# Rescheduling of the expert-weight preparation (norms, high halves, squares, low halves) across the first eight slot tiles

A Trainium2 kernel in raw Bass, reviewed for correctness before it was run.

## The reference

~~~python
import numpy as np
import jax
import jax.numpy as jnp
def _softmax(x, axis=-1):
    return jax.nn.softmax(x, axis=axis)
def _gelu(x):
    return jax.nn.gelu(x, approximate=True)
def _silu(x):
    return jax.nn.silu(x)
def _sigmoid(x):
    return jax.nn.sigmoid(x)
def _layernorm(x, axis=-1, eps=1e-05):
    m = jnp.mean(x, axis=axis, keepdims=True)
    v = jnp.var(x, axis=axis, keepdims=True)
    return (x - m) / jnp.sqrt(v + eps)
def _scatter_add(tgt, idx, src, axis=0):
    return tgt.at[idx].add(src)
def _segment_sum(src, seg, n):
    return jax.ops.segment_sum(src, seg, n)
kernel_name = 'mk_adaln_d1_jaxref_r8_571bf2'
def setup_inputs(seed: int=0):
    np.random.seed(seed)
    _w = jnp.asarray
    def _L0_attn_setup():
        import jax, jax.numpy as jnp
        import numpy as np
        ROPE_THETA = 10000.0
        def rope(t, rot_dim):
            S = t.shape[-2]
            half = rot_dim // 2
            inv_freq = 1.0 / ROPE_THETA ** (jnp.arange(0, rot_dim, 2, dtype=jnp.float32) / rot_dim)
            freqs = jnp.arange(S, dtype=jnp.float32)[:, None] * inv_freq[None, :]
            freqs = jnp.repeat(freqs, 2, axis=-1)
            cos, sin = (jnp.cos(freqs), jnp.sin(freqs))
            t_rot, t_pass = (t[..., :rot_dim], t[..., rot_dim:])
            x = t_rot.reshape(*t_rot.shape[:-1], half, 2)
            rh = jnp.stack([-x[..., 1], x[..., 0]], axis=-1).reshape(t_rot.shape)
            t_rot = t_rot * cos + rh * sin
            return jnp.concatenate([t_rot, t_pass], axis=-1)
        def feature_map(x):
            norm = jnp.sqrt(jnp.sum(x * x, axis=-1, keepdims=True))
            return x / jnp.maximum(norm, 1e-12)
        key = jax.random.key(seed)
        kx, kwi, kwo = jax.random.split(key, 3)
        B, S, D = (8, 512, 256)
        scale = 0.02
        return {'X': jax.random.normal(kx, (B, S, D), dtype=jnp.float32), 'W_in': jax.random.normal(kwi, (3 * D, D), dtype=jnp.float32) * scale, 'b_in': jnp.zeros((3 * D,), dtype=jnp.float32), 'W_out': jax.random.normal(kwo, (D, D), dtype=jnp.float32) * scale, 'b_out': jnp.zeros((D,), dtype=jnp.float32)}
    _L0_attn_in = _L0_attn_setup()
    def _L0_ffn_setup():
        import jax, jax.numpy as jnp
        import numpy as np
        E = 8
        H = 256
        F = 704
        TOPK = 2
        key = jax.random.key(seed)
        ks = jax.random.split(key, 5)
        std = 0.02
        x = jax.random.normal(ks[0], (4, 256, H), dtype=jnp.float32)
        router_w = jax.random.normal(ks[1], (E, H), dtype=jnp.float32) * std
        Wg = jax.random.normal(ks[2], (E, F, H), dtype=jnp.float32) * std
        Wu = jax.random.normal(ks[3], (E, F, H), dtype=jnp.float32) * std
        Wd = jax.random.normal(ks[4], (E, H, F), dtype=jnp.float32) * std
        return {'x': x, 'router_w': router_w, 'Wg': Wg, 'Wu': Wu, 'Wd': Wd}
    _L0_ffn_in = _L0_ffn_setup()
    _L0_c = _w((lambda *s: np.random.randn(*s).astype(np.float32) * 0.05)(4, 256))
    _L0_wmod = _w((lambda *s: np.random.randn(*s).astype(np.float32) * 0.05)(256, 6 * 256) * 256 ** (-0.5))
    _d = {'L0_attn_X': _L0_attn_in['X'], 'L0_attn_W_in': _L0_attn_in['W_in'], 'L0_attn_b_in': _L0_attn_in['b_in'], 'L0_attn_W_out': _L0_attn_in['W_out'], 'L0_attn_b_out': _L0_attn_in['b_out'], 'L0_ffn_router_w': _L0_ffn_in['router_w'], 'L0_ffn_Wg': _L0_ffn_in['Wg'], 'L0_ffn_Wu': _L0_ffn_in['Wu'], 'L0_ffn_Wd': _L0_ffn_in['Wd'], 'L0_c': _L0_c, 'L0_wmod': _L0_wmod}
    _x0 = _d['L0_attn_X']
    _d['L0_attn_X'] = jax.random.normal(jax.random.fold_in(jax.random.key(seed), 1), (4, 256, 256), dtype=_x0.dtype)
    del _x0
    return _d
def reference(L0_attn_X, L0_attn_W_in, L0_attn_b_in, L0_attn_W_out, L0_attn_b_out, L0_ffn_router_w, L0_ffn_Wg, L0_ffn_Wu, L0_ffn_Wd, L0_c, L0_wmod):
    def _L0_attn_ref(X, W_in, b_in, W_out, b_out):
        import jax, jax.numpy as jnp
        import numpy as np
        ROPE_THETA = 10000.0
        def rope(t, rot_dim):
            S = t.shape[-2]
            half = rot_dim // 2
            inv_freq = 1.0 / ROPE_THETA ** (jnp.arange(0, rot_dim, 2, dtype=jnp.float32) / rot_dim)
            freqs = jnp.arange(S, dtype=jnp.float32)[:, None] * inv_freq[None, :]
            freqs = jnp.repeat(freqs, 2, axis=-1)
            cos, sin = (jnp.cos(freqs), jnp.sin(freqs))
            t_rot, t_pass = (t[..., :rot_dim], t[..., rot_dim:])
            x = t_rot.reshape(*t_rot.shape[:-1], half, 2)
            rh = jnp.stack([-x[..., 1], x[..., 0]], axis=-1).reshape(t_rot.shape)
            t_rot = t_rot * cos + rh * sin
            return jnp.concatenate([t_rot, t_pass], axis=-1)
        def feature_map(x):
            norm = jnp.sqrt(jnp.sum(x * x, axis=-1, keepdims=True))
            return x / jnp.maximum(norm, 1e-12)
        D = X.shape[-1]
        QKV = jnp.einsum('bsd,ed->bse', X, W_in) + b_in
        Q, K, V = jnp.split(QKV, 3, axis=-1)
        rot_dim = D // 2
        Q = rope(Q, rot_dim)
        K = rope(K, rot_dim)
        A = jnp.sum(feature_map(K) * V, axis=-2)
        Y = A[:, None, :] * Q
        Y = jnp.einsum('bsd,ed->bse', Y, W_out) + b_out
        return Y + X
    def _L0_ffn_ref(x, router_w, Wg, Wu, Wd):
        import jax, jax.numpy as jnp
        import numpy as np
        E = 8
        H = 256
        F = 704
        TOPK = 2
        orig_shape = x.shape
        xt = x.reshape(-1, orig_shape[-1])
        logits = xt @ router_w.T
        probs = jax.nn.softmax(logits, axis=-1)
        topk_w, topk_idx = jax.lax.top_k(probs, TOPK)
        topk_w = topk_w / jnp.sum(topk_w, axis=-1, keepdims=True)
        onehot = jax.nn.one_hot(topk_idx, E, dtype=topk_w.dtype)
        comb = jnp.einsum('tk,tke->te', topk_w, onehot)
        out = jnp.zeros_like(xt)
        for e in range(E):
            gate = jax.nn.silu(xt @ Wg[e].T)
            up = xt @ Wu[e].T
            out = out + gate * up @ Wd[e].T * comb[:, e:e + 1]
        return out.reshape(orig_shape)
    x = L0_attn_X
    mod = (_silu(L0_c) @ L0_wmod).reshape(L0_c.shape[0], 6, 1, -1)
    sa, ca, ga, sb, cb, gb = (mod[:, 0], mod[:, 1], mod[:, 2], mod[:, 3], mod[:, 4], mod[:, 5])
    ga = (2 * (ga >= 0) - 1) * jnp.maximum(jnp.abs(ga), 0.25)
    gb = (2 * (gb >= 0) - 1) * jnp.maximum(jnp.abs(gb), 0.25)
    h = _layernorm(x, axis=-1) * (1 + ca) + sa
    x = x + ga * _L0_attn_ref(h, L0_attn_W_in, L0_attn_b_in, L0_attn_W_out, L0_attn_b_out)
    h = _layernorm(x, axis=-1) * (1 + cb) + sb
    x = x + gb * _L0_ffn_ref(h, L0_ffn_router_w, L0_ffn_Wg, L0_ffn_Wu, L0_ffn_Wd)
    return x
_drawn_inputs = setup_inputs
def setup_inputs(seed=0):
    import zlib
    import numpy as np
    out = dict(_drawn_inputs(seed))
    spreads = {'L0_attn_b_in': (0.0, 0.66), 'L0_attn_b_out': (0.0, 0.348)}
    factors = {'L0_attn_W_in': 3.551,
     'L0_attn_W_out': 3.371,
     'L0_ffn_router_w': 8.0,
     'L0_ffn_Wg': 8.0,
     'L0_ffn_Wu': 8.0,
     'L0_ffn_Wd': 8.0}
    for name, (base, spread) in spreads.items():
        noise = np.random.default_rng([zlib.crc32(name.encode()), seed]).standard_normal(out[name].shape)
        drawn = base * np.exp(spread * noise) if base else spread * noise
        out[name] = jnp.asarray(drawn.astype(out[name].dtype))
    for name, factor in factors.items():
        out[name] = (out[name] * factor).astype(out[name].dtype)
    return out
~~~

## The kernel before

This version passed the check below.

Parts that the change does not touch are left out, as marked.

~~~python
from contextlib import ExitStack
import numpy as np
import concourse.bass as bass
from concourse import mybir
ALU = mybir.AluOpType
ACT = mybir.ActivationFunctionType
AX = mybir.AxisListType
F32 = mybir.dt.float32
U32 = mybir.dt.uint32
I32 = mybir.dt.int32
F16 = mybir.dt.float16
BF16 = mybir.dt.bfloat16
P = 128
B, S, D = 4, 256, 256
E, F = 8, 704
TOKENS = B * S
TT = TOKENS // P
TB = S // P
DC = D // P
FC = (F + P - 1) // P
LAST_FROM = F - P
SLOT_TILES = (2 * TOKENS + E * (P - 1)) // P
NT = 24
GATE = D
UNSCALE, UNSCALE_UP, BACK = 2 * D, 2 * D + 1, 2 * D + 2
ROW_ALL = 2 * D + 3
PIECE = 256
PIECES = [min(PIECE, F - PIECE * n) for n in range((F + PIECE - 1) // PIECE)]
# ... lines 29 to 31 left out
UNIT_COLS = max(W1_MAT, W2_EXP)
MODS = 6
SHIFT_A, SCALE_A, GATE_A, SHIFT_B, SCALE_B, GATE_B = range(MODS)
STAGED = 5
LEAST = 1e-30
EPS = 1e-5
TINY = 1e-24
GATE_MIN = 0.25
ROW_NORM = 2.0 ** 14
ACT_MAX = 61440.0
NORMED_MAX = float(np.sqrt(D))
INVERSE_ROOT = 190.37 * 2.0 ** 23
WEIGHT_UP = 2.0 ** 14
UNROLL = 4
TURNS = (SLOT_TILES - 1) // UNROLL
PEELED_LAST = range(1 + TURNS * UNROLL, SLOT_TILES)
PAIRS = 2 * TT
PLACES = 4
C_ID, C_TRI, C_ONE = 0, P, 2 * P
C_PART = 3 * P
C_REV = 4 * P
C_STEP = C_REV + E
C_TILE = C_STEP + 8
C_TOKEN = C_TILE + NT + 1
C_LOW = C_TOKEN + PAIRS
C_COLS = C_LOW + P
S_BQ, S_BSWAP = 0, 2
S_ROUTER = 3
S_COLS = S_ROUTER + DC * E
W_UNSCALE, W_UP, W_BACK, W_SCALE, W_SCALE2, W_INVERSE, W_UNSCALE2, W_COLS = 0, 1, 2, 3, 5, 6, 8, 9
W1_OF, W2_OF = 0, 1
PREPARED = [(0, W1_OF), (1, W1_OF), (0, W2_OF), (2, W1_OF), (1, W2_OF), (3, W1_OF), (2, W2_OF), (4, W1_OF),
            (3, W2_OF), (5, W1_OF), (4, W2_OF), (6, W1_OF), (5, W2_OF), (7, W1_OF), (6, W2_OF), (7, W2_OF)]
UNITS = [(e, m) for e, of in PREPARED for m in ((0, 1) if of == W1_OF else (2,))]
NTH = {prep: n for n, prep in enumerate(PREPARED)}
UNIT = {unit: n for n, unit in enumerate(UNITS)}
# ... lines 68 to 103 left out
def layer(nc, X, W_in, b_kv, b_out, W_out, small_d, w1_d, w2_d, cond, wmod,
          keep_d, rot_feature_d, rot_token_d, out):
    ctx = ExitStack()
    with ctx:
        def sb(name, cols, dt=F32, parts=P):
            return ctx.enter_context(nc.sbuf_tensor(name, [parts, cols], dt))
        def sem(name):
            return ctx.enter_context(nc.semaphore(name))
        rows_d = nc.dram_tensor("token_rows", (TOKENS, ROW_ALL), F32, kind="Internal").ap()
        modrow_d = nc.dram_tensor("mod_rows", (B, 4 * D + 3), F32, kind="Internal").ap()
        bank = [ctx.enter_context(nc.psum_tensor(f"bank{i}", [P, 512], F32)) for i in range(8)]
# ... lines 115 to 202 left out
        NR = TT * E
# ... lines 204 to 233 left out
            w = buf.shape[1] // ring
            return buf[:, (b % ring) * w:(b % ring + 1) * w]
        def kv_at(b, t):
            return of_batch(kv, b, 2)[:, t * 2 * D:(t + 1) * 2 * D]
        def tok(b):
            return slice(b * TB, (b + 1) * TB)
        def rows_of(b):
            return rows1[:, b % 2 * TB * D:(b % 2 + 1) * TB * D]
        def row_at(b, t):
            return rows_of(b)[:, t * D:(t + 1) * D]
        def unit_out(buf1, buf2, e, m, part):
            if m == 2:
                at = (2 * e + part) * W2_EXP
                return buf2[:, at:at + W2_EXP]
            at = (2 * e + part) * W1_EXP + m * W1_MAT
            return buf1[:, at:at + W1_MAT]
        def unit_cols(m):
            return W2_EXP if m == 2 else W1_MAT
        def units_of(e, of):
            return [(e, 0), (e, 1)] if of == W1_OF else [(e, 2)]
        def scale_of(e, m):
            c = W_COLS * e + (W_SCALE2 if m == 2 else W_SCALE + m)
            return w_scale[:, c:c + 1]
        W1_pairs = W1_16.rearrange("p (x m c f) -> p x m c f", m=2, c=DC, f=F)
        names = """const_in small_in cond_in rotf_in rott_in win_in wout_in bkv_in bout_in modrow_out modb_in ga_in gates_out
            half_ok veps_ok veps2_ok ident_ok cond_ok modA_done modA_ok modrow_done raw_ok plus_ok modB_done modB_ok modrow_ok dchain
            stat_ok rstd_ok xn_ok t_done hT_ok kv_done q_done kvsb_ok
            ksq_ok kchain kvp_ok kinv_ok q0_ok qr_ok q1_ok a_done asum_ok wA_ok y_done gated_ok x2_ok stat2_ok
            rstd2_ok xn2_ok th_done h2T_ok r_done hrow_ok row_hi_ok row_lo_ok x2_out
            expo_ok sub_ok sel_ok sums_ok cnt_done tile_ok tokens_ok place_ok table_done source_ok dest_ok wt_ok wt_done weights_ok
            sumsq_ok norm_done wscale_ok hi_ok lo_ok
            gu_done sig_ok act_ok xt_done slot_ok slot_weight_ok unscale_ok at_done act_hi_ok act_lo_ok down_done y_ok""".split()
        s = {n: sem(n) for n in names}
        x_in = [sem(f"x_in{b}") for b in range(B)]
        staged_in = [sem(f"staged_in{r}") for r in range(STAGED)]
        xs_in = [sem(f"xs_in{r}") for r in range(4)]
        rows_out = [sem(f"rows_out{r}") for r in range(2)]
        y_out = [sem(f"y_out{r}") for r in range(2)]
        wmod_in = [sem(f"wmod_in{n}") for n in range(3)]
        def wait_places(eng, e, of):
            if e == 3 and of == W2_OF:
                eng.wait_ge(s["modB_done"], 1)
                eng.wait_ge(s["modrow_ok"], 1)
                eng.wait_ge(s["y_done"], B)
            if e == 4:
                eng.wait_ge(s["modB_done"], 1)
                eng.wait_ge(s["q_done"], B)
                eng.wait_ge(s["kvsb_ok"], B * TB)
                eng.wait_ge(s["kvp_ok"], B * TB)
                eng.wait_ge(s["qr_ok"], B)
                eng.wait_ge(s["y_done"], B)
                eng.wait_ge(s["modrow_out"], 16)
            if e == 6:
                eng.wait_ge(s["hrow_ok"], B)
                eng.wait_ge(s["x2_ok"], B)
                eng.wait_ge(s["cnt_done"], 1)
                eng.wait_ge(s["wt_done"], 1)
        def turns(eng, step):
            for j in range(1 + 2 * UNROLL):
                step(0, j)
            with eng.Fori(2, TURNS) as i:
                for c in range(1, 1 + UNROLL):
                    step(i, c)
            for j in PEELED_LAST:
                step(0, j)
        def at_tile(table, i, c):
            return table.get(c, []) if isinstance(i, int) and i == 0 else []
        def last(i, c):
            return isinstance(i, int) and c == SLOT_TILES - 1
        TILE_NORM = {1: [(3, W2_OF)], 2: [(5, W1_OF), (4, W2_OF)], 4: [(6, W1_OF), (5, W2_OF)], 6: [(7, W1_OF), (6, W2_OF)],
                     7: [(7, W2_OF)]}
        TILE_HIGH = {0: [(4, 1)], 1: [(3, 2)], 2: [(5, 0), (5, 1)], 4: [(6, 0), (6, 1)], 6: [(7, 0), (7, 1)], 7: [(7, 2)]}
        TILE_SQUARES = {0: [(3, 2)], 1: [(5, 1)], 3: [(6, 0), (6, 1)], 5: [(7, 0), (7, 1)]}
        TILE_HIGH_END = {2: [(4, 2)], 4: [(5, 2)], 6: [(6, 2)]}
        TILE_SQUARES_END = {0: [(5, 0)], 1: [(4, 2)], 3: [(5, 2)], 5: [(6, 2)], 6: [(7, 2)]}
        TILE_LOW = {0: [(4, 0)], 3: [(4, 2)], 5: [(5, 2)], 6: [(7, 0)], 7: [(6, 2), (7, 2)]}
        TILE_LOW_END = {0: [(4, 1)], 1: [(3, 2)], 2: [(5, 0), (5, 1)], 4: [(6, 0), (6, 1)], 6: [(7, 1)]}
        block = ctx.enter_context(nc.Block())
        @block.sync
        def _(sp):
            def load_x(b):
                sp.dma_start(v3(of_batch(x, b), TB), X[b].rearrange("(t p) d -> p t d", p=P)).then_inc(x_in[b], 16)
            def load_wmod(n):
                sp.dma_start(wmod_sb[:, n * DC * 2 * D:(n + 1) * DC * 2 * D],
                             wmod[:, n * DC * 2 * D:(n + 1) * DC * 2 * D]).then_inc(wmod_in[n], 16)
            load_x(0)
            sp.dma_start(keep[:], keep_d).then_inc(s["const_in"], 16)
            load_x(1)
            load_wmod(1)
            load_wmod(2)
            sp.dma_start(bias_kv, b_kv.rearrange("(a n) -> a n", a=1).to_broadcast([P, 2 * D])).then_inc(s["bkv_in"], 16)
            sp.dma_start(rot_token, rot_token_d).then_inc(s["rott_in"], 16)
            sp.dma_start(rot_feature, rot_feature_d).then_inc(s["rotf_in"], 16)
            load_x(2)
            load_x(3)
            sp.dma_start(out_row, b_out).then_inc(s["bout_in"], 16)
            sp.dma_start(w_outT, W_out).then_inc(s["wout_in"], 16)
            def load(n):
                e, m = UNITS[n]
                if n >= STAGED:
                    sp.wait_ge(s["lo_ok"], n - STAGED + 1)
                src = w2_d[e] if m == 2 else w1_d[e, :, m * W1_MAT:(m + 1) * W1_MAT]
                sp.dma_start(staged[n % STAGED][:, 0:unit_cols(m)], src).then_inc(staged_in[n % STAGED], 16)
            for n in range(STAGED):
                load(n)
            sp.wait_ge(s["modrow_ok"], 1)
            sp.dma_start(modrow_d, modrow).then_inc(s["modrow_out"], 16)
            sp.wait_ge(s["modrow_out"], 16)
            for b in range(B):
                sp.dma_start(of_batch(ga_b, b), modrow_d[b:b + 1, 0:D].to_broadcast([P, D])).then_inc(s["ga_in"], 16)
            for b in range(B):
                sp.dma_start(of_batch(mod_b, b), modrow_d[b:b + 1, D:3 * D].to_broadcast([P, 2 * D])).then_inc(s["modb_in"], 16)
            for b in range(B):
                sp.dma_start(rows_d[b * S:(b + 1) * S, GATE:], modrow_d[b:b + 1, 3 * D:].to_broadcast([S, D + 3])).then_inc(s["gates_out"], 16)
            def store_x2(b):
                sp.wait_ge(s["x2_ok"], b + 1)
                sp.dma_start(out[b * S:(b + 1) * S].rearrange("(t p) d -> p t d", p=P),
                             v3(of_batch(x, b), TB)).then_inc(s["x2_out"], 16)
            def store_rows(b):
                sp.wait_ge(s["row_lo_ok"], TB * (b + 1))
                sp.dma_start(rows_d[b * S:(b + 1) * S, 0:D].rearrange("(t p) n -> p t n", p=P), v3(rows_of(b), TB)).then_inc(rows_out[b % 2], 16)
            load(5)
            store_x2(0)
            load(6)
            load(7)
            store_x2(1)
            load(8)
            load(9)
            load(10)
            store_x2(2)
            load(11)
            store_rows(0)
            store_x2(3)
            store_rows(1)
            load(12)
            store_rows(2)
            store_rows(3)
            for n in range(13, len(UNITS)):
                load(n)
            sp.wait_ge(s["gates_out"], 16 * B)
            sp.wait_ge(s["x2_out"], 16 * B)
            for r in range(2):
                sp.wait_ge(y_out[r], 16 * len(range(r, SLOT_TILES, 2)))
        @block.tensor
        def _(pe):
            def norm(e, of):
                n = NTH[e, of]
                pe.wait_ge(s["sumsq_ok"], UNIT[units_of(e, of)[-1]] + 1)
                if n:
                    pe.wait_ge(s["wscale_ok"], n)
                else:
                    pe.wait_ge(s["const_in"], 16)
                to, at, count = (bank[0][:, 0:2], 3 * e, 2) if of == W1_OF else (bank[0][:, 2:3], 3 * e + 2, 1)
                pe.matmul(to, keep[:, C_ONE:C_ONE + P], sumsq[:, at:at + count], start=True, stop=True).then_inc(s["norm_done"], 1)
            def mod_columns(ms, done):
# ... lines 389 to 513 left out
            turn_x(2)
            norm(0, W1_OF)
            queries(1)
            y_of_q(0)
            keys_values(2, 0)
            keys_values(2, 1)
            norm(1, W1_OF)
            attention_sum(1)
            y_of_h(1)
            norm(0, W2_OF)
            queries(2)
            turn_x(3)
            y_of_q(1)
            keys_values(3, 0)
            keys_values(3, 1)
            norm(2, W1_OF)
            attention_sum(2)
            y_of_h(2)
            norm(1, W2_OF)
            turn_x2(0)
            queries(3)
# ... lines 535 to 541 left out
            turn_x2(2)
            norm(3, W1_OF)
            router(2)
            turn_x2(3)
            norm(2, W2_OF)
            router(3)
            pe.wait_ge(s["sel_ok"], 1)
# ... lines 549 to 551 left out
            pe.matmul(count_p, keep[:, C_PART:C_PART + P], tiles_sum[3][:, SUM0 + NR - E:SUM0 + NR],
                      start=True, stop=True).then_inc(s["cnt_done"], 1)
            pe.wait_ge(s["tokens_ok"], 1)
            for i in range(PAIRS):
                pe.wait_ge(s["place_ok"], i // PLACES + 1)
                mm = pe.matmul(table_p, one_hot_place[:, i * P:(i + 1) * P], token_tile[:, i * (NT + 1):(i + 1) * (NT + 1)],
                               start=(i == 0), stop=(i == PAIRS - 1))
            mm.then_inc(s["table_done"], 1)
            norm(4, W1_OF)
            pe.wait_ge(s["wt_ok"], 2)
            for i in range(PAIRS):
                mm = pe.matmul(weights_p, one_hot_place[:, i * P:(i + 1) * P], weight_tile[:, i * 2 * NT:(i + 1) * 2 * NT],
                               start=(i == 0), stop=(i == PAIRS - 1))
            mm.then_inc(s["wt_done"], 1)
            def turn_slots(i, c):
                pe.wait_ge(xs_in[c % 4], 16 * (i + c // 4) + 16)
                if not (isinstance(i, int) and 4 * i + c < 1):
                    pe.wait_ge(s["slot_ok"], 4 * i + c)
                else:
                    pe.wait_ge(s["ident_ok"], 1)
                rows16 = xs[c % 4][:, 0:D].bitcast(F16)
                for k in range(4):
                    mm = pe.transpose(slots_p[:, k * P:(k + 1) * P], rows16[:, k * P:(k + 1) * P], ident16[:])
                mm.then_inc(s["xt_done"], 1)
            def gate_up(i, c):
                e = pe.value_load(tile_ei[0:1, bass.ds(4 * i + c, 1)], min_val=0, max_val=E - 1)
                pe.wait_ge(s["slot_ok"], 4 * i + c + 1)
                terms = [(half, kc, part) for kc in range(DC) for half, part in ((slot_hi, 0), (slot_hi, 1), (slot_lo, 0))]
                for n, w in enumerate(PIECES):
                    for k, (half, kc, part) in enumerate(terms):
                        mm = pe.matmul(bank[2 + n][:, 0:2 * w], half[:, kc * P:(kc + 1) * P],
                                       W1_pairs[:, bass.ds(e * 2 + part, 1), :, kc, n * PIECE:n * PIECE + w],
                                       start=(k == 0), stop=(k == len(terms) - 1))
                    mm.then_inc(s["gu_done"], 1)
            def turn_act(i, c):
                pe.wait_ge(s["act_ok"], len(PIECES) * (4 * i + c + 1))
                for fc in range(FC):
                    at = min(fc * P, LAST_FROM)
                    bk, col = (bank[5], fc * P) if fc < 4 else (bank[6], (fc - 4) * P)
                    mm = pe.transpose(bk[:, col:col + P], act[:, at:at + P], keep[:, C_ID:C_ID + P])
                    if fc == 3:
                        mm.then_inc(s["at_done"], 1)
                mm.then_inc(s["at_done"], 1)
            def down(i, c):
                e = pe.value_load(tile_ei[0:1, bass.ds(4 * i + c, 1)], min_val=0, max_val=E - 1)
                if isinstance(i, int) and i == 0 and c < E:
                    pe.wait_ge(s["lo_ok"], max(UNIT[k, 2] for k in range(c + 1)) + 1)
                pe.wait_ge(s["act_lo_ok"], 2 * (4 * i + c + 1))
                if not (isinstance(i, int) and 4 * i + c < 1):
                    pe.wait_ge(s["y_ok"], 4 * i + c)
                terms = [(a, fc, part) for a, part in ((act_hi, 0), (act_hi, 1), (act_lo, 0)) for fc in range(FC)]
                for k, (a, fc, part) in enumerate(terms):
                    mm = pe.matmul(bank[7][:, 0:D], a[:, fc * P:(fc + 1) * P],
                                   W2_16[:, bass.ds(e * 2 * W2_EXP + part * W2_EXP + fc * D, D)],
                                   start=(k == 0), stop=(k == len(terms) - 1))
                mm.then_inc(s["down_done"], 1)
            turn_slots(0, 0)
            pe.wait_ge(s["tile_ok"], 1)
            def tile_step(i, c):
                if isinstance(i, int) and i == 0 and c < E:
                    pe.wait_ge(s["lo_ok"], max(UNIT[k, 1] for k in range(c + 1)) + 1)
                gate_up(i, c)
                if not last(i, c):
                    turn_slots(i, c + 1)
                for prep in at_tile(TILE_NORM, i, c):
                    norm(*prep)
                if c >= 1:
                    down(i, c - 1)
                turn_act(i, c)
            turns(pe, tile_step)
            down(0, SLOT_TILES - 1)
        @block.scalar
        def _(sc):
            sc.dma_start(cond_raw[:], cond).then_inc(s["cond_in"], 16)
            sc.dma_start(wmod_sb[:, 0:DC * 2 * D], wmod[:, 0:DC * 2 * D]).then_inc(wmod_in[0], 16)
            sc.dma_start(w_inT, W_in).then_inc(s["win_in"], 16)
            sc.dma_start(small[:], small_d).then_inc(s["small_in"], 16)
            sc.wait_ge(s["cond_in"], 16)
            sc.activation(condT[:], cond_raw[:], ACT.Silu).then_inc(s["cond_ok"], 1)
            sc.wait_ge(s["const_in"], 16)
            sc.activation(ident16[:], keep[:, C_ID:C_ID + P], ACT.Copy).then_inc(s["ident_ok"], 1)
            def squares(e, m):
                n = UNIT[e, m]
                if m != 1:
                    wait_places(sc, e, W2_OF if m == 2 else W1_OF)
                sc.wait_ge(staged_in[n % STAGED], 16 * (n // STAGED + 1))
                sc.activation(unit_out(W1_b16, W2_b16, e, m, 0), staged[n % STAGED][:, 0:unit_cols(m)], ACT.Square,
                              accum_out=sumsq[:, 3 * e + m:3 * e + m + 1]).then_inc(s["sumsq_ok"], 1)
            def high(e, m):
                n = UNIT[e, m]
                sc.wait_ge(s["wscale_ok"], NTH[e, W2_OF if m == 2 else W1_OF] + 1)
                sc.activation(unit_out(W1_16, W2_16, e, m, 0), staged[n % STAGED][:, 0:unit_cols(m)], ACT.Identity,
                              scale=scale_of(e, m)).then_inc(s["hi_ok"], 1)
            def modulated(b):
                sc.wait_ge(s["t_done"], b + 1)
                for dc in range(DC):
                    sc.activation(hT[:, dc * TOKENS + b * S:dc * TOKENS + (b + 1) * S],
                                  bank[2][:, dc * S:(dc + 1) * S], ACT.Identity,
                                  scale=modcol(SCALE_A, dc, b), bias=modcol(SHIFT_A, dc, b)).then_inc(s["hT_ok"], 1)
            def key_squares(b, t):
                sc.wait_ge(s["kvsb_ok"], b * TB + t + 1)
                j = b * TB + t
                if j >= 2:
                    sc.wait_ge(s["ksq_ok"], j - 1)
                sc.activation(sink[j % 2][:], kv_at(b, t)[:, 0:D], ACT.Square, accum_out=ksq[:, j:j + 1]).then_inc(s["ksq_ok"], 1)
            def query_pass(b):
                sc.wait_ge(s["q_done"], b + 1)
                if b == 0:
                    sc.wait_ge(s["small_in"], 16)
                if b >= 2:
                    sc.wait_ge(s["y_done"], b - 1)
                sc.activation(of_batch(qT, b, 2)[:, S:2 * S], bank[6][:, 0:S], ACT.Identity,
                              bias=small[:, S_BQ + 1:S_BQ + 2]).then_inc(s["q1_ok"], 1)
            def weighted_out(b):
                sc.wait_ge(s["a_done"], b + 1)
                sc.activation(attn_sum[:, b * DC:(b + 1) * DC], attn_p, ACT.Copy).then_inc(s["asum_ok"], 1)
                sc.wait_ge(s["asum_ok"], b + 1)
                if b >= 2:
                    sc.wait_ge(s["y_done"], b - 1)
                elif b == 0:
                    sc.wait_ge(s["wout_in"], 16)
                for dc in range(DC):
                    sc.activation(of_batch(wA, b, 2)[:, dc * D:(dc + 1) * D], w_outT[:, dc * D:(dc + 1) * D], ACT.Identity,
                                  scale=attn_sum[:, b * DC + dc:b * DC + dc + 1]).then_inc(s["wA_ok"], 1)
            def modulated2(b):
                sc.wait_ge(s["th_done"], b + 1)
                if b:
                    sc.wait_ge(s["r_done"], b)
                for dc in range(DC):
                    sc.activation(h2T[:, dc * S:(dc + 1) * S], bank[1][:, dc * S:(dc + 1) * S], ACT.Identity,
                                  scale=modcol(SCALE_B, dc, b), bias=modcol(SHIFT_B, dc, b)).then_inc(s["h2T_ok"], 1)
            def row_high(b):
                sc.wait_ge(s["hrow_ok"], b + 1)
                if b >= 2:
                    sc.wait_ge(rows_out[b % 2], 16)
                for t in range(TB):
                    sc.activation(row_at(b, t)[:, 0:D // 2].bitcast(F16), xn2[b][:, t * D:(t + 1) * D],
                                  ACT.Copy).then_inc(s["row_hi_ok"], 1)
            def raw_rows(n):
# ... lines 691 to 753 left out
            def tile_step(i, c):
# ... lines 755 to 759 left out
                if not last(i, c):
                    slots_out(i, c + 1)
                for unit in at_tile(TILE_HIGH, i, c):
                    high(*unit)
                for unit in at_tile(TILE_SQUARES, i, c):
                    squares(*unit)
                sc.wait_ge(s["at_done"], 2 * (4 * i + c) + 1)
                sc.activation(act_hi[:, 0:4 * P], bank[5][:], ACT.Copy).then_inc(s["act_hi_ok"], 1)
                sc.wait_ge(s["at_done"], 2 * (4 * i + c) + 2)
                sc.activation(act_hi[:, 4 * P:6 * P], bank[6][:, 0:2 * P], ACT.Copy).then_inc(s["act_hi_ok"], 1)
                for unit in at_tile(TILE_HIGH_END, i, c):
                    high(*unit)
                for unit in at_tile(TILE_SQUARES_END, i, c):
                    squares(*unit)
            slots_out(0, 0)
# ... lines 775 to 781 left out
        def _(ve):
            links = [0]
            def link(ins):
                links[0] += 1
                ins.then_inc(s["dchain"], 1)
                ve.wait_ge(s["dchain"], links[0])
            def power_scale(e, of):
                ve.wait_ge(s["norm_done"], NTH[e, of] + 1)
                at = W_COLS * e
                if of == W1_OF:
                    bits = bank[0][:, 0:2].bitcast(I32)
                    unscale2, scale2 = w_scale_bits[:, at + W_UNSCALE:at + W_UNSCALE + 2], w_scale_bits[:, at + W_SCALE:at + W_SCALE + 2]
# ... lines 794 to 928 left out
            keys_values(1, 1)
            power_scale(0, W1_OF)
            queries(1)
            low(0, 0)
# ... lines 933 to 935 left out
            keys_values(2, 1)
            power_scale(1, W1_OF)
            low(0, 1)
            second_normed(0)
            power_scale(0, W2_OF)
            low(1, 0)
            queries(2)
# ... lines 943 to 946 left out
            keys_values(3, 1)
            power_scale(2, W1_OF)
            low(1, 1)
            power_scale(1, W2_OF)
            low(0, 2)
            queries(3)
# ... lines 953 to 961 left out
            second_normed(3)
            power_scale(3, W1_OF)
            low(1, 2)
            power_scale(2, W2_OF)
            ve.tensor_scalar(pad_row[:], keep[:, C_TOKEN:C_TOKEN + 1], float(TOKENS), None, ALU.add)
            ve.wait_ge(s["kvp_ok"], B * TB)
# ... lines 968 to 1005 left out
            link(ve.tensor_reduce(slot[:], v3(picked, PAIRS), AX.X, ALU.add))
            ve.wait_ge(s["y_done"], B)
            ve.wait_ge(s["wA_ok"], DC * B)
            before = v3(at_or_before, PAIRS)
            link(ve.tensor_tensor(before, bc_mid(keep[:, C_TILE:C_TILE + NT + 1], PAIRS), bc_last(slot[:], NT + 1), ALU.is_le))
            link(ve.tensor_reduce(slot_tile[:], before, AX.X, ALU.add))
            ve.tensor_tensor(slot_low[:], slot[:], slot_tile[:], ALU.subtract).then_inc(s["dchain"], 1)
            links[0] += 1
            ve.tensor_tensor(v3(token_tile, PAIRS), before, bc_last(keep[:, C_TOKEN:C_TOKEN + PAIRS], NT + 1),
                             ALU.mult).then_inc(s["tokens_ok"], 1)
            ve.wait_ge(s["dchain"], links[0])
            for i in range(0, PAIRS, PLACES):
                ve.tensor_tensor(v3(one_hot_place[:, i * P:(i + PLACES) * P], PLACES), bc_mid(keep[:, C_LOW:C_LOW + P], PLACES),
                                 bc_last(slot_low[:, i:i + PLACES], P), ALU.is_equal).then_inc(s["place_ok"], 1)
            link(ve.tensor_tensor(v3(til, NT), bc_mid(incl, NT), bc_last(keep[:, C_TILE:C_TILE + NT], E), ALU.is_le))
            link(ve.tensor_reduce(tile_e[:], v3(til, NT), AX.X, ALU.add))
            ve.tensor_scalar(tile_ei[:], tile_e[:], float(E - 1), None, ALU.min).then_inc(s["tile_ok"], 1)
            ve.wait_ge(s["table_done"], 1)
            link(ve.tensor_copy(table[:, 0:NT + 1], table_p))
            link(ve.tensor_tensor(filled[:], table[:, 0:NT], table[:, 1:NT + 1], ALU.subtract))
            ve.tensor_scalar(source_i[:], filled[:], -1.0, 0.0, ALU.add, ALU.max).then_inc(s["source_ok"], 1)
            link(ve.tensor_scalar(nobody[:], filled[:], 0.5, pad_row[:, 0:1], ALU.is_lt, ALU.mult))
            link(ve.tensor_tensor(nobody[:], nobody[:], filled[:], ALU.add))
            ve.tensor_scalar(dest_i[:], nobody[:], -1.0, None, ALU.add).then_inc(s["dest_ok"], 1)
            ve.wait_ge(s["expo_ok"], 1)
            link(ve.tensor_tensor(v3(picked, 2), v3(choice, 2), bc_mid(expo, 2), ALU.mult))
            link(ve.tensor_reduce(weight[:], v3(picked, PAIRS), AX.X, ALU.add))
            link(ve.tensor_tensor(weight_sum[:], weight[:, 0:TT], weight[:, TT:PAIRS], ALU.add))
            link(ve.reciprocal(weight_sum[:], weight_sum[:]))
            link(ve.scalar_tensor_tensor(v3(weight[:], 2), v3(weight[:], 2), WEIGHT_UP, bc_mid(weight_sum[:], 2), ALU.mult, ALU.mult))
            link(ve.tensor_copy(weight16[0][:], weight[:]))
            ve.wait_ge(s["hrow_ok"], B)
            ve.tensor_tensor(v3(one_hot_tile, PAIRS), before[:, :, 0:NT], before[:, :, 1:NT + 1], ALU.subtract)
            link(ve.tensor_tensor(weight16[1][:], weight[:], weight16[0][:], ALU.subtract))
            for n in range(2):
                ve.tensor_tensor(v3(weight_tile, PAIRS)[:, :, n * NT:(n + 1) * NT], v3(one_hot_tile, PAIRS),
                                 bc_last(weight16[n][:], NT), ALU.mult).then_inc(s["wt_ok"], 1)
            power_scale(4, W1_OF)
            ve.wait_ge(s["wt_done"], 1)
            link(ve.tensor_copy(weights_of[:, NT:3 * NT], weights_p))
            ve.tensor_tensor(weights_of[:, 0:NT], weights_of[:, NT:2 * NT], weights_of[:, 2 * NT:3 * NT],
                             ALU.add).then_inc(s["weights_ok"], 1)
            low(3, 0)
            low(3, 1)
            low(2, 2)
            def mult_pieces(i, c):
                for n, w in enumerate(PIECES):
                    ve.wait_ge(s["sig_ok"], len(PIECES) * (4 * i + c) + n + 1)
                    ve.scalar_tensor_tensor(act[:, n * PIECE:n * PIECE + w], bank[2 + n][:, w:2 * w],
                                            unscale[c % 2][:, 1:2], sig[:, n * PIECE:n * PIECE + w],
                                            ALU.mult, ALU.mult).then_inc(s["act_ok"], 1)
            def result(i, c, r):
                ve.wait_ge(s["down_done"], 4 * i + c + 1)
                ve.wait_ge(s["slot_weight_ok"], 4 * i + c + 1)
                if not (isinstance(i, int) and 4 * i + c < 2):
                    ve.wait_ge(y_out[r], 16 * (2 * i + c // 2))
                ve.scalar_tensor_tensor(y_sb[r], bank[7][:, 0:D], slot_weight[c % 4][:, 1:2], xs[c % 4][:, GATE:GATE + D],
                                        ALU.mult, ALU.mult).then_inc(s["y_ok"], 1)
            def tile_step(i, c):
                mult_pieces(i, c)
                for prep in at_tile(TILE_NORM, i, c):
                    power_scale(*prep)
                for unit in at_tile(TILE_LOW, i, c):
                    low(*unit)
                if c >= 1:
                    result(i, c - 1, (c - 1) % 2)
                for h, (bk, cols) in enumerate(((bank[5][:], slice(0, 4 * P)), (bank[6][:, 0:2 * P], slice(4 * P, 6 * P)))):
                    ve.wait_ge(s["act_hi_ok"], 2 * (4 * i + c) + h + 1)
                    ve.tensor_tensor(act_lo[:, cols], bk, act_hi[:, cols], ALU.subtract).then_inc(s["act_lo_ok"], 1)
                for unit in at_tile(TILE_LOW_END, i, c):
                    low(*unit)
            turns(ve, tile_step)
            result(0, SLOT_TILES - 1, (SLOT_TILES - 1) % 2)
        @block.gpsimd
        def _(po):
            klinks = [0]
            po.memset(half_neg[:], -0.5).then_inc(s["half_ok"], 1)
            po.wait_ge(s["half_ok"], 1)
            def klink(ins):
                klinks[0] += 1
                ins.then_inc(s["kchain"], 1)
                po.wait_ge(s["kchain"], klinks[0])
            def two(ap):
                return ap.rearrange("p (i two) -> p i two", two=2)
            def keys(b, t):
                if b == 0:
                    po.wait_ge(s["rott_in"], 16)
                if b >= 2:
                    po.wait_ge(s["a_done"], b - 1)
                j = b * TB + t
                po.wait_ge(s["kvsb_ok"], j + 1)
                here = kv_at(b, t)
                k1, turned = here[:, 0:P], ksw[:, t * P:(t + 1) * P]
                klink(po.tensor_tensor(two(turned), two(k1)[:, :, ::-1], two(rot_token[:, (2 + t) * P:(3 + t) * P]), ALU.mult))
                po.wait_ge(s["ksq_ok"], j + 1)
                klink(po.tensor_tensor(k1, k1, rot_token[:, t * P:(t + 1) * P], ALU.mult))
                klink(po.tensor_tensor(k1, k1, turned, ALU.add))
                c = (b % 2 * TB + t) * D
                po.tensor_tensor(kvp[:, c:c + D], here[:, 0:D], here[:, D:2 * D], ALU.mult).then_inc(s["kvp_ok"], 1)
            def first_root(b):
                po.wait_ge(s["veps_ok"], b + 1)
                po.tensor_tensor(rstd[:, tok(b)], var_eps[:, tok(b)], half_neg[:, 0:TB], ALU.pow).then_inc(s["rstd_ok"], 1)
            def second_root(b):
                po.wait_ge(s["veps2_ok"], b + 1)
                po.tensor_tensor(rstd2[:, tok(b)], var_eps2[:, tok(b)], half_neg[:, 0:TB], ALU.pow).then_inc(s["rstd2_ok"], 1)
            def key_inverse(b):
                po.wait_ge(s["ksq_ok"], TB * (b + 1))
                klink(po.tensor_scalar(ksq[:, tok(b)], ksq[:, tok(b)], TINY, None, ALU.max))
                po.tensor_tensor(kinv[:, tok(b)], ksq[:, tok(b)], half_neg[:, 0:TB], ALU.pow).then_inc(s["kinv_ok"], 1)
            def queries(b):
                po.wait_ge(s["q0_ok"], 2 * (b + 1))
                q = of_batch(qT, b, 2)[:, 0:S]
                po.tensor_tensor(q, q, qsin, ALU.add).then_inc(s["qr_ok"], 1)
            def rows(b):
                if b == 0:
                    po.wait_ge(s["modb_in"], 16 * B)
                po.wait_ge(s["th_done"], b + 1)
                h, m = v3(xn2[b][:], TB), of_batch(mod_b, b)
                klink(po.tensor_tensor(h, h, bc_mid(m[:, D:2 * D], TB), ALU.mult))
                po.tensor_tensor(h, h, bc_mid(m[:, 0:D], TB), ALU.add).then_inc(s["hrow_ok"], 1)
            first_root(0)
            first_root(1)
            first_root(2)
            first_root(3)
            keys(0, 0)
            keys(0, 1)
            key_inverse(0)
            queries(0)
            keys(1, 0)
            keys(1, 1)
            key_inverse(1)
            queries(1)
            keys(2, 0)
            second_root(0)
            keys(2, 1)
            key_inverse(2)
            queries(2)
            second_root(1)
            keys(3, 0)
# ... lines 1145 to 1190 left out
_ORDER = ["L0_attn_X", "L0_attn_W_in", "L0_attn_b_in", "L0_attn_W_out", "L0_attn_b_out", "L0_ffn_router_w",
          "L0_ffn_Wg", "L0_ffn_Wu", "L0_ffn_Wd", "L0_c", "L0_wmod"]
def kernel(**inputs):
# ... lines 1194 to 1200 left out
    args = [nc.dram_tensor(f"in_{n}", a.shape, F32, kind="ExternalInput").ap() for n, a in arrays.items()]
    out = nc.dram_tensor("out", (TOKENS + P, D), F32, kind="ExternalOutput").ap()
# ... lines 1203 to 1206 left out
~~~

## The change

The weights of experts 3 to 7 are still being split into high and low 16-bit halves while the first slot tiles run. The change spreads this work more evenly: usually one norm per tile, with squares and high halves spread out likewise and the low halves mostly placed at the end of VectorE's tile step. A new table, `TILE_NORM_END`, places the last norm after the activations of tile 7 have been transposed. The order of units on each engine stays that of `PREPARED`, so the counting semaphores keep their meaning.

~~~diff
--- before.py
+++ after.py
@@ -299,16 +299,19 @@
         def at_tile(table, i, c):
             return table.get(c, []) if isinstance(i, int) and i == 0 else []
         def last(i, c):
             return isinstance(i, int) and c == SLOT_TILES - 1
-        TILE_NORM = {1: [(3, W2_OF)], 2: [(5, W1_OF), (4, W2_OF)], 4: [(6, W1_OF), (5, W2_OF)], 6: [(7, W1_OF), (6, W2_OF)],
-                     7: [(7, W2_OF)]}
-        TILE_HIGH = {0: [(4, 1)], 1: [(3, 2)], 2: [(5, 0), (5, 1)], 4: [(6, 0), (6, 1)], 6: [(7, 0), (7, 1)], 7: [(7, 2)]}
-        TILE_SQUARES = {0: [(3, 2)], 1: [(5, 1)], 3: [(6, 0), (6, 1)], 5: [(7, 0), (7, 1)]}
-        TILE_HIGH_END = {2: [(4, 2)], 4: [(5, 2)], 6: [(6, 2)]}
-        TILE_SQUARES_END = {0: [(5, 0)], 1: [(4, 2)], 3: [(5, 2)], 5: [(6, 2)], 6: [(7, 2)]}
-        TILE_LOW = {0: [(4, 0)], 3: [(4, 2)], 5: [(5, 2)], 6: [(7, 0)], 7: [(6, 2), (7, 2)]}
-        TILE_LOW_END = {0: [(4, 1)], 1: [(3, 2)], 2: [(5, 0), (5, 1)], 4: [(6, 0), (6, 1)], 6: [(7, 1)]}
+        TILE_NORM = {1: [(3, W2_OF)], 2: [(5, W1_OF)], 3: [(4, W2_OF)], 4: [(6, W1_OF)], 5: [(5, W2_OF)], 6: [(7, W1_OF)],
+                     7: [(6, W2_OF)]}
+        TILE_NORM_END = {7: [(7, W2_OF)]}
+        TILE_HIGH = {0: [(4, 1)], 1: [(3, 2)], 2: [(5, 0), (5, 1)], 3: [(4, 2)], 4: [(6, 0), (6, 1)], 5: [(5, 2)],
+                     6: [(7, 0), (7, 1)], 7: [(6, 2)]}
+        TILE_SQUARES = {0: [(3, 2)], 1: [(5, 1)], 3: [(6, 1)], 5: [(7, 1)]}
+        TILE_HIGH_END = {7: [(7, 2)]}
+        TILE_SQUARES_END = {0: [(5, 0)], 1: [(4, 2)], 2: [(6, 0)], 3: [(5, 2)], 4: [(7, 0)], 5: [(6, 2)], 6: [(7, 2)]}
+        TILE_LOW = {0: [(4, 0)]}
+        TILE_LOW_END = {0: [(4, 1)], 1: [(3, 2)], 2: [(5, 0), (5, 1)], 3: [(4, 2)], 4: [(6, 0), (6, 1)], 5: [(5, 2)],
+                        6: [(7, 0), (7, 1)], 7: [(6, 2), (7, 2)]}
         block = ctx.enter_context(nc.Block())
         @block.sync
         def _(sp):
             def load_x(b):
@@ -617,8 +620,10 @@
                     norm(*prep)
                 if c >= 1:
                     down(i, c - 1)
                 turn_act(i, c)
+                for prep in at_tile(TILE_NORM_END, i, c):
+                    norm(*prep)
             turns(pe, tile_step)
             down(0, SLOT_TILES - 1)
         @block.scalar
         def _(sc):
@@ -1071,8 +1076,10 @@
                     result(i, c - 1, (c - 1) % 2)
                 for h, (bk, cols) in enumerate(((bank[5][:], slice(0, 4 * P)), (bank[6][:, 0:2 * P], slice(4 * P, 6 * P)))):
                     ve.wait_ge(s["act_hi_ok"], 2 * (4 * i + c) + h + 1)
                     ve.tensor_tensor(act_lo[:, cols], bk, act_hi[:, cols], ALU.subtract).then_inc(s["act_lo_ok"], 1)
+                for prep in at_tile(TILE_NORM_END, i, c):
+                    power_scale(*prep)
                 for unit in at_tile(TILE_LOW_END, i, c):
                     low(*unit)
             turns(ve, tile_step)
             result(0, SLOT_TILES - 1, (SLOT_TILES - 1) % 2)
~~~

## The check

The check is the build for the chip, then a run in the instruction-level simulator with its race detector on. The run must end, and the outputs must be finite and agree with the reference within bounds. The ways it can end:

A. it passes
B. a data race: two accesses to the same memory (SBUF, PSUM or DRAM) that nothing orders, a PSUM bank conflict among them
C. a semaphore race: a wait that different increments can meet, or an increment or clear that is not ordered with a wait and can change what the wait sees
D. deadlock or hang: instructions wait on each other for ever, whether the build finds the cycle, the simulator stops, or the run times out
E. NaN or inf turns up in an output or on the way
F. wrong values: finite, but they differ from the reference by more than the check allows
G. a read of memory that was never written or still holds another tile's data, or an access out of bounds
H. the build refuses the kernel: no space, an operand or instruction that the hardware rules do not allow, or a check of the builder such as low-precision accumulation
I. the chip stops the program with an error

## The review, before the run

**Order of units.** `UNITS` gives (4,0)=11, (4,1)=12, (3,2)=13, (5,0)=14, (5,1)=15, (4,2)=16, (6,0)=17, (6,1)=18, (5,2)=19, (7,0)=20, (7,1)=21, (6,2)=22, (7,2)=23. Each engine must issue in this order, because `sumsq_ok`, `hi_ok`, `lo_ok` and `wscale_ok` are plain counts.
- New squares run 13, 14, …, 23 in order.
- New highs run 12, …, 23 in order.
- New lows run 11, …, 23 in order.
- Norms run 8, …, 15 in order, on both PE and VectorE.
- No unit is dropped or repeated.

**Staging ring.** `load(n)` waits for `lo_ok` ≥ n−4. The tightest squares:
- (6,0) at the end of tile 2 needs low 12, done at the end of tile 0.
- (7,0) at the end of tile 4 needs low 15, done at the end of tile 2.
- (7,1) in tile 5 needs low 16, done at the end of tile 3.
- (7,2) at the end of tile 6 needs low 18, done at the end of tile 4.

All are met. `wait_places` for expert 6 asks only for counts reached before the tile loop.

**Norms and scales.** Each norm has its squares in an earlier tile. It waits for the previous `wscale_ok` before it rewrites `bank[0]`. ScalarE's `high` waits for `wscale_ok`, and VectorE posts that in the same tile before `result`. No new PSUM conflict is visible, and the arithmetic is unchanged.

**Low halves against the matmuls.** This is the riskiest part. PE in tile c waits for `UNIT[k, 1]` before `gate_up`. It then calls `down(i, c - 1)`, which waits for `lo_ok` ≥ `max(UNIT[k, 2] for k in range(c + 1)) + 1` with its own c. VectorE in tile c runs `mult_pieces`, `power_scale`, the `TILE_LOW` units, `result(i, c - 1)`, the `act_lo` subtractions, `TILE_NORM_END`, and then the `TILE_LOW_END` units. `result(c-1)` waits for `down_done`, so a low that `down(c-1)` needs must be issued before `result` in tile c.
- Tile 4, `down(3)`: needs low 13, at the end of tile 1. Safe.
- Tile 5: `gate_up` needs 15 (end of tile 2) and `down(4)` needs 16 (end of tile 3). Safe.
- Tile 6: `gate_up` needs 18 (end of tile 4) and `down(5)` needs 19 (end of tile 5). Safe.
- Tile 7: `gate_up` needs 21 (end of tile 6). Safe.
- Tile 7, `down(6)`: waits for `lo_ok` ≥ 22+1 = 23. Lows 0 to 21 give 22. Unit (6,2) is now in `TILE_LOW_END[7]`, after `result(0, 6, 0)`.

**Tile 7 traced.** `turns` unrolls j = 0…8 with i = 0, so the guard `i == 0 and c < E` holds for `down(0, 6)`.
- PE issues `gate_up(7)`, `turn_slots(8)` and `norm(6, W2_OF)`, then stops in `down(0, 6)` at `lo_ok` ≥ 23 with the count at 22.
- VectorE finishes `mult_pieces(7)` and `power_scale(6, W2_OF)`. It finds no `TILE_LOW[7]` and enters `result(0, 6, 0)`, where `ve.wait_ge(s["down_done"], 4 * i + c + 1)` asks for 7 while the count is 6.
- The low that would raise `lo_ok` to 23 lies behind that wait, and the `down` that would raise `down_done` to 7 lies behind PE's wait.
- ScalarE can run `high(6, 2)`, but then waits for `at_done` ≥ 15, which needs `turn_act(7)`, behind `down(6)`.
- SP has issued all its loads and waits for `y_out`.

The waits form a cycle that no engine breaks. The old table held `7: [(6, 2), (7, 2)]` in `TILE_LOW`, ahead of `result`, which closed this gap.

Least trusted place: `TILE_LOW_END[7]` holding (6, 2). The body of `low` is not shown, but one `lo_ok` per unit follows from the waits in `load` and `down`.

Chances: A 3%, B 1%, C 1%, D 93%, E 0%, F 1%, G 0.5%, H 0.5%, I 0%.

Forecast: D.

## The result

The version deadlocked.

~~~text
DeadlockException: Deadlock detected!
simulate(): machine quiescent with 8 timeline(s) still parked — deadlock:
  core 0 I-141: parked on SemWait { wait: SyncWait { sync_type: semaphore, id: 204, ant_name: Some("y_out0"), wait_mode: sem_ge_imm, wait_value: Some(192), wait_reg: None }, receive_overhead_ns: 0 }
  core 0 I-2058: parked on SemWait { wait: SyncWait { sync_type: semaphore, id: 176, ant_name: Some("lo_ok"), wait_mode: sem_ge_imm, wait_value: Some(23), wait_reg: None }, receive_overhead_ns: 12 }
  core 0 I-4201: parked on SemWait { wait: SyncWait { sync_type: semaphore, id: 184, ant_name: Some("at_done"), wait_mode: sem_ge_imm, wait_value: Some(15), wait_reg: None }, receive_overhead_ns: 8 }
  core 0 I-4203: parked on DeviceAcquire { device: Engine { engine: Activation, component: WAIT_STAGE }, role: OTHER, parts: DeviceParts { mask: 65535, mode: 0 } }
  core 0 I-4205: parked on DeviceAcquire { device: Engine { engine: Activation, component: WAIT_STAGE }, role: OTHER, parts: DeviceParts { mask: 65535, mode: 0 } }
  core 0 I-4207: parked on DeviceAcquire { device: Engine { engine: Activation, component: WAIT_STAGE }, role: OTHER, parts: DeviceParts { mask: 65535, mode: 0 } }
  core 0 I-4967: parked on SemWait { wait: SyncWait { sync_type: semaphore, id: 187, ant_name: Some("down_done"), wait_mode: sem_ge_imm, wait_value: Some(7), wait_reg: None }, receive_overhead_ns: 11 }
  core 0 I-5555: parked on SemWait { wait: SyncWait { sync_type: semaphore, id: 188, ant_name: Some("y_ok"), wait_mode: sem_ge_imm, wait_value: Some(7), wait_reg: None }, receive_overhead_ns: 8 }
  Core 0: PE waits for DVE, DVE waits for PE.
  The program has branches, so an instruction said to be still to come may never run.
  Core 0: PE is stuck at I-2058 (EventSemaphore, just before kernel.py:607): lo_ok (Sem176) is 22 and must be >= 23. DVE I-4982 (TensorScalarPtr, kernel.py:819) would add 1, but comes 9 instructions after I-4967, where DVE is stuck; 1 more instruction would add to it.
  Core 0: DVE is stuck at I-4967 (EventSemaphore, just before kernel.py:1067): down_done (Sem187) is 6 and must be >= 7. PE I-2150 (Matmult, kernel.py:607) would add 1, but comes 30 instructions after I-2058, where PE is stuck; 8 more instructions would add to it.
  Core 0: ACT is stuck at I-4201 (Activation, kernel.py:772): at_done (Sem184) is 14 and must be >= 15. PE I-2155 (Matmult, kernel.py:594) would add 1, but comes 34 instructions after I-2058, where PE is stuck; 15 more instructions would add to it.
[cut]
~~~

## The repair

A later version passed the same check. Against the failing version:

~~~diff
--- before.py
+++ after.py
@@ -295,28 +295,28 @@
                 for c in range(1, 1 + UNROLL):
                     step(i, c)
             for j in PEELED_LAST:
                 step(0, j)
         def at_tile(table, i, c):
             return table.get(c, []) if isinstance(i, int) and i == 0 else []
         def last(i, c):
             return isinstance(i, int) and c == SLOT_TILES - 1
         TILE_NORM = {1: [(3, W2_OF)], 2: [(5, W1_OF)], 3: [(4, W2_OF)], 4: [(6, W1_OF)], 5: [(5, W2_OF)], 6: [(7, W1_OF)],
-                     7: [(6, W2_OF)]}
-        TILE_NORM_END = {7: [(7, W2_OF)]}
+                     7: [(7, W2_OF)]}
+        TILE_NORM_END = {6: [(6, W2_OF)]}
         TILE_HIGH = {0: [(4, 1)], 1: [(3, 2)], 2: [(5, 0), (5, 1)], 3: [(4, 2)], 4: [(6, 0), (6, 1)], 5: [(5, 2)],
-                     6: [(7, 0), (7, 1)], 7: [(6, 2)]}
+                     6: [(7, 0), (7, 1)], 7: [(7, 2)]}
         TILE_SQUARES = {0: [(3, 2)], 1: [(5, 1)], 3: [(6, 1)], 5: [(7, 1)]}
-        TILE_HIGH_END = {7: [(7, 2)]}
+        TILE_HIGH_END = {6: [(6, 2)]}
         TILE_SQUARES_END = {0: [(5, 0)], 1: [(4, 2)], 2: [(6, 0)], 3: [(5, 2)], 4: [(7, 0)], 5: [(6, 2)], 6: [(7, 2)]}
         TILE_LOW = {0: [(4, 0)]}
         TILE_LOW_END = {0: [(4, 1)], 1: [(3, 2)], 2: [(5, 0), (5, 1)], 3: [(4, 2)], 4: [(6, 0), (6, 1)], 5: [(5, 2)],
-                        6: [(7, 0), (7, 1)], 7: [(6, 2), (7, 2)]}
+                        6: [(7, 0), (7, 1), (6, 2)], 7: [(7, 2)]}
         block = ctx.enter_context(nc.Block())
         @block.sync
         def _(sp):
             def load_x(b):
                 sp.dma_start(v3(of_batch(x, b), TB), X[b].rearrange("(t p) d -> p t d", p=P)).then_inc(x_in[b], 16)
             def load_wmod(n):
                 sp.dma_start(wmod_sb[:, n * DC * 2 * D:(n + 1) * DC * 2 * D],
                              wmod[:, n * DC * 2 * D:(n + 1) * DC * 2 * D]).then_inc(wmod_in[n], 16)
             load_x(0)
~~~

## Which parts matter

Each of these was run through the same check:

- only the part of the repair at lines 304 to 309 (from `7: [(6, W2_OF)]}`) of the failing version: deadlocked, as before
- only the part of the repair at lines 313 to 313 (from `6: [(7, 0), (7, 1)], 7: [(6, 2), (7, 2)]}`) of the failing version: deadlocked, as before

## Why

**The fault.** The change moved the low half of unit (6, 2) to `7: [(6, 2), (7, 2)]` in `TILE_LOW_END`. Before, the same entry stood in `TILE_LOW`. Both tables belong to VectorE's tile step, but `result(i, c - 1, (c - 1) % 2)` stands between them.

**Code order in the step with c = 7.** `turns` unrolls j = 0 to 8 with i = 0, so this step is straight-line code.
- PE runs `gate_up`, `turn_slots(0, 8)`, `norm(6, W2_OF)`, then `down(0, 6)`. At the head of `down` is the wait `max(UNIT[k, 2] for k in range(c + 1)) + 1`. With c = 6 this is UNIT[6, 2] + 1 = 23. The matmul that raises `down_done` comes after that wait, and `turn_act` comes after `down`.
- VectorE runs `mult_pieces`, `power_scale(6, W2_OF)`, nothing from `TILE_LOW`, then `result(0, 6, 0)`. That waits for `down_done` ≥ 0 + 6 + 1 = 7. The lows of `TILE_LOW_END` come after it.

**Who waits for whom.** Lows 0 to 21 have been issued, so `lo_ok` is 22. PE needs 23, and the increment is behind VectorE's wait. `down(0, 0)` to `down(0, 5)` are done, so `down_done` is 6. VectorE needs 7, and the increment is behind PE's wait. The tool prints both values: "lo_ok (Sem176) is 22 and must be >= 23" and "down_done (Sem187) is 6 and must be >= 7".

The other parked timelines follow from this. ACT needs `at_done` ≥ 2·7 + 1 = 15 from `turn_act`. SP's final wait for `y_out0` is 16·12 = 192. The wait for `y_ok` ≥ 7 needs the result that VectorE cannot reach.

**The general deadline.** `down(e)` runs in tile e + 1, and VectorE stops there for it in `result`. Low (e, 2) must therefore be issued by the end of tile e, or in tile e + 1 before `result`. Units (3, 2), (4, 2), (5, 2) and (7, 2) are issued at the end of tiles 1, 3, 5 and 7 and meet it. Only (6, 2) was late.

**The repair.** It has two parts, and each alone still deadlocked.
- Line 313 moves low (6, 2) to the end of tile 6, ahead of the wait that depends on it.
- Lines 304 to 309 move what that low depends on: norm (6, W2_OF) to `TILE_NORM_END[6]` and high (6, 2) to `TILE_HIGH_END[6]`.

With lines 304 to 309 alone, the low stays behind `result` and by the code the printed cycle remains. With line 313 alone, the low is issued in tile 6, while `power_scale(6, W2_OF)`, which posts the `wscale_ok` that `high(6, 2)` waits for, comes later on VectorE in tile 7. If `low` waits for `hi_ok`, VectorE then waits for ACT and ACT for VectorE. The body of `low` and the messages of these two runs are not shown, so this second cycle is an inference.

Together the parts cure the order: the norm, the scale, the high half and the low half of (6, 2) all stand at the end of tile 6, ahead of the waits of tile 7. Lines 304 to 309 also move norm (7, W2_OF) and high (7, 2) to an earlier place in tile 7. No run separates these moves. By the code they look unnecessary, since low (7, 2) is first needed in tile 8.

A smaller repair may be to put (6, 2) alone back into `TILE_LOW` for tile 7 of the failing version. Its norm and high come before the blocking waits there. This was not run.

## On a chip

The kernel would hang on a chip as well, because PE and VectorE would each sit at a semaphore wait whose increment stands later in the other's own instruction stream. This rests on the code and on the Trainium skill's "Debugging Trainium Hangs", which names an unsatisfiable set of semaphore waits as a cause of kernel hangs; the execute would end in a timeout.

## The review in hindsight

The review was right, in the letter and in the values: `lo_ok` 22 against 23, `down_done` 6 against 7, `at_done` 15.

The step that decided it was to write out VectorE's order inside one tile step and draw the rule from it: "a low that `down(c-1)` needs must be issued before `result` in tile c". It then tested tiles 4 to 7 against that rule and the wait of `gate_up` instead of stopping at the order of units, which was correct and would have looked reassuring. It also checked that the guard in `down` holds at c = 6.

It inferred from the waits in `load` and `down` that `low` posts one `lo_ok` per unit. The tool agrees: after VectorE's stop it finds one instruction that adds to `lo_ok` and "1 more", which are the two remaining units.

Two statements are inaccurate. The squares listed as the tightest for the staging ring are not the tightest: (5, 2) at the end of tile 3 needs low 14, done at the end of tile 2, which is closer and is also met. The review also says of `wscale_ok` that "VectorE posts that in the same tile before `result`". For (7, W2_OF) the new `TILE_NORM_END` puts `power_scale` after `result`. It is harmless here, because high (7, 2) is in `TILE_HIGH_END[7]`.

## What to carry to other kernels

When work is moved within a step between engines that run in program order, keeping the order of the moved items is not enough. List for each item the waits of its own engine that now stand ahead of it, and check that none of them depends on the item through another engine. If an item moves to a place ahead of its producers, move them as well: here moving the low half alone, or the norms and high halves alone, still deadlocked.
